# A change to a kernel

A Trainium2 kernel in raw Bass. Each change is traced through the code before it is run; then its result is given, and at the end why.

## The inputs

From the reference program:

~~~python
kernel_name = 'mk_adj_preln_d2_adj_r2_a82a8f'
~~~

The reference program's inputs, by name, type and shape:

~~~text
x: float32 [4096, 256]
adj: float32 [4096, 4096]
L0_gnn_ptr: int32 [33]
L0_gnn_Wq: float32 [256, 256]
L0_gnn_bq: float32 [256]
L0_gnn_Wk: float32 [256, 256]
L0_gnn_bk: float32 [256]
L0_gnn_Wv: float32 [256, 256]
L0_gnn_bv: float32 [256]
L1_gnn_W: float32 [256, 256]
~~~

## The kernel

This version passes the check below. Parts that the changes do not touch are left out, as marked.

~~~python
import math
import concourse.bass as bass
from concourse import mybir
from contextlib import ExitStack
from dataclasses import dataclass
F32 = mybir.dt.float32
BF16 = mybir.dt.bfloat16
F32R = mybir.dt.float32r
I32 = mybir.dt.int32
ALU = mybir.AluOpType
ACT = mybir.ActivationFunctionType
AX = mybir.AxisListType
P = 128
LN_EPS = 1e-5
FAR = -1.0e6
# ... lines 16 to 19 left out
PUSHED_OUT = 1.0e30
UPPER_BANK = (5, 0)
# ... lines 22 to 25 left out
class Step:
# ... lines 27 to 30 left out
    def plus(self, d):
        over = (self.par + d) // 2
        return Step(self.n + d, self.m + over, (self.par + d) % 2, (self.mp + over) % 2)
    def tile(self, half):
        return self.m + half * self.par
def step_at(n):
    return Step(n, n // 2, n % 2, (n // 2) % 2)
def graph_layers_kernel(nc, x, adj, ptr, Wq, bq, Wk, bk, Wv, bv, W, out):
    N, D = x.shape
    T = N // P
    HT = T // 2
    KD = D // P
    CH = 512
    BPC = CH // P
    NG = N // CH
    HALF = N // 2
    HC = HALF // CH
    NPTR = ptr.shape[0]
    QD = 4
    RB = P // QD
    QC = N // QD
    NQ = 4
    CC = QC // NQ
    KB = CC // RB
    PAIRS = HT // 2
    BATCH_END = (PAIRS // 2, PAIRS)
    XW = D + 2
    HALFWAY = HT // 2
    FIRST_CHUNKS = ([(t, q) for t in range(4) for q in range(2)] + [(t, q) for q in range(2, NQ) for t in range(2)]
                    + [(t, q) for t in range(2, 4) for q in range(2, NQ)])
    FIRST = len(FIRST_CHUNKS)
# ... lines 62 to 64 left out
    adj_t = adj.rearrange("(t p) n -> t p n", p=P)
# ... lines 66 to 68 left out
    with ctx:
        def sb(name, shape, dt=F32):
            return ctx.enter_context(nc.sbuf_tensor(name, shape, dt))
        def sem(name):
            return ctx.enter_context(nc.semaphore(name))
        x1_dram = nc.dram_tensor("x1_scratch", [N, XW], F32, kind="Internal").ap()
        x1_pairs = x1_dram.rearrange("(i j p) d -> i p j d", j=2, p=P)[:, :, :, 0:D]
        x1_halves = x1_dram.rearrange("(h s p) d -> s p h d", p=P, h=2)
# ... lines 77 to 104 left out
        tot = sb("tot", [P, 2])
        bn1 = sb("bn1", [P, 2, 6])
        mv1 = sb("mv1", [P, 2, 2])
# ... lines 108 to 116 left out
        size = sb("size", [P, 2, 2])
        norms_in = sb("norms_in", [P, T, 2])
# ... lines 119 to 125 stand in the diff
            return nc.alloc_sbuf_tensor_at(name, shape, dt, offset=region[where] + offset)
        values = place("values", [P, T, XW], "values")
        qx = place("qx", [P, T, XW], "qx")
        graph_row = place("graph_row", [P, N], "graph", dt=BF16)
        xin = place("xin", [P, 2, BPC, D], "adjL", N * 4)
# ... lines 131 to 137 stand in the diff
                words *= n
            first = next(small)
            for _ in range(-(-words // P) - 1):
                next(small)
# ... lines 142 to 160 stand in the diff
        q_lo = place("q_lo", [P, KD, P], "small", stage_at + KD * P * 4, F32R)
        keysU_hi = place("keysU_hi", [P, KD, HALF], "keys", 0, F32R)
        keysU_lo = place("keysU_lo", [P, KD, HALF], "keys", KD * HALF * 4, F32R)
# ... lines 164 to 168 left out
        adjL = place("adjL", [P, 2, N], "adjL")
        adjU = place("adjU", [P, N], "adjU")
# ... lines 171 to 174 left out
        product = place("product", [P, T, XW], "low")
        X_hi = place("X_hi", [P, T, XW], "qx", 0, F32R)
        X_lo = place("X_lo", [P, T, XW], "low", 0, F32R)
# ... lines 178 to 184 stand in the diff
        res = place("res", [P, T, XW], "adjU")
        x1_all = place("x1_all", [P, T, D], "keys")
# ... lines 187 to 189 left out
        BATCH_COLS = [(slice(None), slice(None), slice(first, end)) for first, end in
                      zip((0,) + BATCH_END, BATCH_END)]
        msq_slots = quarters(point_sq[:, 2])
        pair_sq = point_sq[:, 0:2].rearrange("p a (u m) -> p a u m", u=QD)
# ... lines 194 to 199 left out
        adjL_t = adjL[:, :, :].rearrange("p a (t c) -> p a t c", c=P)
# ... lines 201 to 206 left out
        bank = [bank0[:, :], bank12[:, 0:CH], bank12[:, CH:2 * CH], bank34[:, 0:CH], bank34[:, CH:2 * CH],
# ... lines 208 to 235 left out
        s_v = sem("values_copied")
        s_window = sem("adj_upper_window_in")
# ... lines 238 to 244 stand in the diff
        s_seen = sem("waits_carried_for_reduces")
        s_sync_seen = sem("waits_carried_for_addresses")
# ... lines 247 to 252 left out
        s_expL = sem("lower_exp_done")
        s_pT_ps = sem("exp_turned")
        s_pT = sem("turned_exp_copied")
        s_pv = sem("group_of_values_summed")
# ... lines 257 to 263 stand in the diff
        s_pushed = sem("far_part_ready_and_block_pushed_out")
        s_early = sem("early_points_ready")
# ... lines 266 to 278 left out
        s_msq = sem("squares_of_pair_kept")
        s_scale = sem("scales_of_batch_ready")
        s_edge = sem("last_columns_ready")
        s_hi = sem("points_high_ready")
# ... lines 283 to 299 left out
        def wait(eng, s, value):
            if not isinstance(value, int) or value > 0:
                eng.wait_ge(s, value)
# ... lines 303 to 318 left out
        def is_step(s, value):
            n = s.n if isinstance(s, Step) else s
            return isinstance(n, int) and n == value
        def after(s, value):
            n = s.n if isinstance(s, Step) else s
            return not isinstance(n, int) or n > value
# ... lines 325 to 332 left out
        def _(sp):
# ... lines 334 to 350 left out
            def x_pair(s):
                wait(sp, s_x1, 2 * s.n - 2)
# ... lines 353 to 361 stand in the diff
                with nc.allow_non_contiguous_dma(reason="two words of each point"):
                    sp.dma_start(norms_slots[a * RB:(a + 1) * RB, :, m, :], x1_norms[a, m, :, :, D:D + 2])\
                      .then_inc(back, 16)
            def mean_adj(t, to, arrived):
                for a in (0, 2, 1, 3):
                    sp.dma_start(to[a * RB:(a + 1) * RB], adj_q[t, a]).then_inc(arrived, 16)
            sp.wait_ge(s_fast, 1)
            flag = sp.value_load(fast[0:1, 0:1], min_val=0, max_val=1)
            with sp.If(flag > 0):
                sp.dma_start(adjU[:, HALF:N], adj_t[HT][:, HALF:N]).then_inc(s_window, 16)
                sp.dma_start(adjU[:, 0:HALF], adj_t[HT][:, 0:HALF]).then_inc(s_beside, 16)
                sp.dma_start(adjL[:, 0], adj_t[0]).then_inc(s_adjL[0], 16)
                sp.wait_ge(s_v_ps, 2 * NG)
                def step(s):
                    nxt = s.plus(1)
# ... lines 377 to 409 stand in the diff
                    x_pair(s)
                    for slot in range(2):
                        wait(sp, s_pT_ps, (2 * s.n + slot) * NG)
                        sp.dma_start(adjL[:, 0], adj_t[s.tile(HALFWAY) + HT * slot]).then_inc(g_adj, 16)
# ... lines 414 to 420 stand in the diff
            def mean_adj_next(t, par):
                sp.wait_ge(d_turned, place_of(t, NQ - 1) + 1)
# ... lines 423 to 443 left out
        def _(pool):
# ... lines 445 to 468 left out
            def points_whole(pieces):
                pool.wait_ge(s_scale, 1)
                for m, u in pieces:
                    t = u * PAIRS + m
                    always(pool)
                    pool.tensor_scalar(product[:, t, 0:D], product[:, t, 0:D], 0.0, v[8][:, t:t + 1], ALU.add, ALU.mult)
                    pool.drain()
                    pool.tensor_copy(X_hi[:, t, 0:D], product[:, t, 0:D])
# ... lines 477 to 493 stand in the diff
                    last = pool.tensor_tensor(res[:, t, 0:D], res[:, t, 0:D], x1_all[:, t, :], ALU.add)
                    if t % BPC == BPC - 1:
                        last.then_inc(s_out_first, 1)
            with pool.If(flag > 0):
                def stage_pair(s):
                    wait(pool, s_qk, (HC + 1) * s.n)
                    stage(s.tile(HALFWAY) + HT)
                    stage_low(s.tile(HALFWAY))
                def mask_lower(s):
                    low = s.tile(HALFWAY)
                    pool.wait_ge(s_adjL[s.par], turns(s))
                    always(pool)
# ... lines 506 to 518 stand in the diff
                    if is_step(s, HT - 2):
                        points_whole(EARLY_PIECES[:BEFORE_LAST])
# ... lines 521 to 535 left out
            with pool.Else():
                def pair(s):
                    for slot in range(2):
                        wait(pool, g_qk, NG * (2 * s.n + slot))
# ... lines 540 to 545 left out
        def _(pe):
# ... lines 547 to 559 left out
            def turn_h(g, par):
                pe.wait_ge(s_norm, g + 1)
                wait(pe, s_hT, KD * g)
# ... lines 563 to 574 left out
            def project(g, par):
                pe.wait_ge(s_hT, KD * (g + 1))
                for w in range(2):
                    for h in range(KD):
                        i = w * KD + h
                        wait(pe, s_kq, 4 * g + i - 3)
                        if i == 0:
                            wait(pe, s_grow, g)
# ... lines 583 to 622 left out
            def product(s, turned_so_far, b=7):
# ... lines 624 to 725 left out
            with pe.Else():
                pe.wait_ge(s_v, 2 * NG)
                def pair(s):
                    for slot in range(2):
# ... lines 730 to 744 left out
                        for c in range(NG):
# ... lines 746 to 751 left out
                            if c == 0:
                                wait(pe, s_x1, n - 1)
# ... lines 754 to 769 left out
        def _(act):
# ... lines 771 to 773 left out
            def relu_h(g, par):
                act.wait_ge(s_hT_ps, g + 1)
                wait(act, s_v_ps, 2 * g - 2)
                for k in range(KD):
                    act.activation(hT_hi[:, par, k, :], bank[k][:, :], ACT.Relu).then_inc(s_hT_hi, 1)
# ... lines 779 to 796 left out
            def project(g, par):
# ... lines 798 to 803 left out
                act.copy(graph_row[:, g * CH:(g + 1) * CH], bank[2][:, :]).then_inc(s_grow, 1)
            deviation(0)
            for n in range(3):
                act.wait_ge(s_wt_ps, n + 1)
                act.copy(wT_hi[:, n].rearrange("p k d -> p (k d)"), bank[2 + n][:, :]).then_inc(s_wt_hi, 1)
# ... lines 809 to 813 left out
            def cent_copy(s, b=7):
                act.wait_ge(s_cT_ps, s.n + 1)
                act.copy(centT[:, s.mp].rearrange("p k u (h a) c -> p h a (k u) c", a=2)[:, :, s.par],
                         bank[b][:, :].rearrange("p (h n c) -> p h n c", h=2, c=RB)).then_inc(s_cT, 1)
            def cent_squares(s):
                act.wait_ge(s_cent, 2 * s.n + 2)
# ... lines 820 to 826 stand in the diff
                kept = 2 + 2 * s.par
                act.wait_ge(s_mx_ps, s.n + 1)
                always(act)
                for slot in range(2):
                    act.activation(junk[:, 2 + slot], bank[b][:, slot * D:(slot + 1) * D], ACT.Square,
                                   accum_out=sq2[:, kept + slot:kept + slot + 1])
                act.copy(to[:, two, s.m, 0:D], bank[b][:, :].rearrange("p (h d) -> p h d", h=2)).then_inc(s_mx, 1)
                act.drain()
                act.copy(msq_slots[:, two, s.m], sq2[:, kept:kept + 2]).then_inc(s_msq, 1)
            done = [0]
# ... lines 837 to 848 stand in the diff
                act.activation(quarters(v[2][:, :])[c], quarters(v[3][:, :])[c], ACT.Ln, bias=ones[:, 0:1])
                act.activation(quarters(v[5][:, :])[c], quarters(v[3][:, :])[c], ACT.Ln, scale=-1.0,
                               bias=ones[:, 0:1]).then_inc(s_fa, 1)
            def point_tanh(batch):
                c = BATCH_COLS[batch]
                asked()
                act.activation(quarters(v[3][:, :])[c], quarters(v[3][:, :])[c], ACT.Tanh).then_inc(s_fa, 1)
            def adj_high(n, q=0):
                act.wait_ge(d_turned, n + 1)
                wait(act, d_mm, n - 3)
                act.copy(adjT_hi[n_slot(n, q)][:, :, :].rearrange("p k c -> p (k c)"), turned[n_slot(n, q)])\
                   .then_inc(d_hi, 1)
            act.wait_ge(s_fast, 1)
            flag = act.value_load(fast[0:1, 0:1], min_val=0, max_val=1)
            def mean_part():
# ... lines 864 to 869 left out
                def mean_out(t, par):
                    act.wait_ge(d_mm, place_of(t, NQ - 1) + 1)
                    bank_of_t = first_mean_bank[t] if isinstance(t, int) and t < 4 else mean_bank[par]
                    act.copy(res[:, t, :], bank_of_t[:, 0:XW]).then_inc(d_nom, 1)
                def mean_squares(t, odd, ready):
                    kept = 6 * odd
                    act.wait_ge(d_r, ready)
                    act.activation(junk[:, 0], res[:, t, 0:D], ACT.Square, scale=rec[:, bass.ds(t, 1)],
                                   accum_out=sq2[:, kept:kept + 1])
                    act.activation(res[:, t, 0:D], res[:, t, 0:D], ACT.Relu, scale=turn[:, bass.ds(t, 1)])
                    act.drain()
                    act.activation(junk[:, 1], res[:, t, 0:D], ACT.Square, accum_out=sq2[:, kept + 1:kept + 2])
                    act.drain()
# ... lines 883 to 895 stand in the diff
                for t in range(2):
# ... lines 897 to 921 left out
            with act.If(flag > 0):
                def exp_upper_rest(s):
                    act.wait_ge(s_maxU, s.n + 1)
                    act.activation(adjU[:, 0:HALF], adjU[:, 0:HALF], ACT.Exp, scale=2.0 * FAR,
                                   bias=neg_top[:, s.par, 1:2], accum_out=esum[:, s.par, 1, 0:1]).then_inc(s_expB, 1)
                def exp_upper(s):
                    act.activation(scores[:, s.par, :], scores[:, s.par, :], ACT.Exp, scale=2.0,
                                   bias=neg_top[:, s.par, 1:2], accum_out=esum[:, s.par, 1, 1:2]).then_inc(s_expU, 1)
                def exp_own(s):
                    act.wait_ge(s_maxL, s.n + 1)
                    act.activation(own[:, s.par, :], own[:, s.par, :], ACT.Exp, scale=2.0,
                                   bias=neg_top[:, s.par, 0:1], accum_out=esum[:, s.par, 0, 1:2]).then_inc(s_own, 1)
                def exp_lower(s):
                    act.activation(adjL[:, s.par], adjL[:, s.par], ACT.Exp, scale=2.0 * FAR,
                                   bias=neg_top[:, s.par, 0:1], accum_out=esum[:, s.par, 0, 0:1]).then_inc(s_expL, 1)
                def step(s):
                    last_step = is_step(s, HT - 1)
                    for c in range(HC + 1):
# ... lines 940 to 942 left out
                        elif c == 2 and after(s, 2):
# ... lines 944 to 950 stand in the diff
                        width = CH if c < HC else P
                        act.wait_ge(s_pT_ps, (HC + 1) * s.n + c + 1)
                        wait(act, s_pv, (HC + 1) * s.n + c - 1)
                        act.copy(probT[:, b].rearrange("p j c -> p (j c)")[:, 0:width], bank[3 + b][:, 0:width])\
                           .then_inc(s_pT, 1)
                        if c == 2 and not last_step:
# ... lines 957 to 967 stand in the diff
                        cent_copy(s.plus(-1))
                    if not last_step:
                        if after(s, 0):
                            cent_squares(s.plus(-1))
# ... lines 972 to 980 stand in the diff
                exp_lower(step_at(0))
# ... lines 982 to 995 stand in the diff
                    for slot in range(2):
                        n = 2 * s.n + slot
                        act.wait_ge(g_max, n + 1)
                        act.activation(adjL[:, 0, :], adjL[:, 0, :], ACT.Exp, scale=2.0, bias=neg_top[:, s.par, slot:slot + 1],
                                       accum_out=esum[:, s.par, slot, 0:1]).then_inc(g_exp, 1)
                        for c in range(NG):
                            act.wait_ge(s_pT_ps, NG * n + c + 1)
                            wait(act, s_pv, NG * n + c - 1)
# ... lines 1004 to 1011 left out
                act.drain()
# ... lines 1013 to 1024 stand in the diff
            def statistics(g, par):
# ... lines 1026 to 1040 left out
            def low_h(g, par):
                for k in range(KD):
                    dve.wait_ge(s_hT_hi, KD * g + k + 1)
                    dve.scalar_tensor_tensor(out=hT_lo[:, par, k, :], in0=bank[k][:, :], scalar=0.0,
                                             in1=hT_hi[:, par, k, :].bitcast(F32), op0=ALU.max,
# ... lines 1046 to 1052 stand in the diff
            dve.tensor_copy(row_no[:, :], row_no_i[:, :])
            dve.wait_ge(s_ident, 3)
# ... lines 1055 to 1089 left out
            def diagonal(g):
                wait(dve, s_grow_ps, g - 1)
# ... lines 1092 to 1096 left out
            def project(g, par):
# ... lines 1098 to 1102 left out
                if gu >= 0:
                    for h in range(KD):
                        dve.wait_ge(s_kq, 4 * g + KD + h + 1)
                        dve.scalar_tensor_tensor(out=keysU_lo[:, h, gu * CH:(gu + 1) * CH], in0=bank[2 + KD + h][:, :],
                                                 scalar=bqk[:, 1, h:h + 1],
                                                 in1=keysU_hi[:, h, gu * CH:(gu + 1) * CH].bitcast(F32),
                                                 op0=ALU.add, op1=ALU.subtract).then_inc(s_key_lo, 1)
                if g < NG - 1:
                    low_h(g + 1, 1 - par)
                for b in range(2):
                    dve.wait_ge(s_v_ps, 2 * g + b + 1)
                    dve.tensor_tensor(val_v[:, g, 2 * b:2 * b + 2, 0:D], bank[6 + b][:, :].rearrange("p (j d) -> p j d", j=2),
# ... lines 1115 to 1141 stand in the diff
                taken[0] += 1
                dve.wait_ge(s_fa, taken[0])
            def ts(o, a, s1, s2, op0, op1=ALU.bypass):
                last = dve.tensor_scalar(o, a, s1, s2, op0, op1) if s2 is not None else dve.tensor_scalar(o, a, s1, None, op0)
                return last
            def tt(o, a, b, op):
                return dve.tensor_tensor(o, a, b, op)
            def artanh_start(a, t1, t2):
# ... lines 1150 to 1154 left out
                tt(t1, t1, t2, ALU.mult).then_inc(s_f, 1)
# ... lines 1156 to 1174 left out
            Vh = [quarters(a[:, :]) for a in v]
            def points_norms(batch):
                c = BATCH_COLS[batch]
                v0, v3, v4 = (Vh[i][c] for i in (0, 3, 4))
                both, most = pair_sq[:, :, :, c[2]], pair_roots[:, :, :, c[2]]
                function_done()
                dve.reciprocal(v0, quarters(roots[:, 0])[c])
                dve.drain()
                tt(both, most, v0.unsqueeze(1).to_broadcast([P, 2, QD, BATCH_END[batch] - c[2].start]), ALU.mult)
                dve.drain()
# ... lines 1185 to 1204 stand in the diff
                dve.drain()
                tt(v1, most[:, 1], both[:, 0], ALU.mult)
# ... lines 1207 to 1243 stand in the diff
                c = BATCH_COLS[batch]
                v6, v7 = (Vh[i][c] for i in (6, 7))
                dve.drain()
                ts(v7, v6, 1e-15, -1.0, ALU.max, ALU.add)
                dve.drain()
                dve.tensor_copy(quarters(X_hi[:, :, D])[c], v7)
                dve.drain()
                tt(quarters(X_lo[:, :, D])[c], v7, quarters(X_hi[:, :, D])[c].bitcast(F32), ALU.subtract)\
                    .then_inc(s_edge, 1)
            def points_low(m):
                for u in range(QD):
                    t = u * PAIRS + m
                    dve.wait_ge(s_hi, (m - BATCH_END[0]) * QD + u + 1)
                    dve.scalar_tensor_tensor(out=X_lo[:, t, 0:D], in0=product[:, t, 0:D], scalar=v[8][:, t:t + 1],
                                             in1=X_hi[:, t, 0:D].bitcast(F32), op0=ALU.mult,
                                             op1=ALU.subtract).then_inc(s_lo, 1)
            def adj_turn(t, par, q, n):
                early = isinstance(t, int) and t < 4
                if q == 0 and early:
                    dve.wait_ge((d_adj[0], d_adj_1, d_adj[1], d_adj_3)[t], 16 * QD)
                elif q == 0:
                    dve.wait_ge(d_adj[par], 16 * QD * (t // 2) if isinstance(t, int) else 8 * QD * t - 8 * QD * par)
# ... lines 1266 to 1269 left out
            def adj_low(n, q=0):
                hi = adjT_hi[n_slot(n, q)][:, :, :].rearrange("p k c -> p (k c)").bitcast(F32)
                dve.wait_ge(d_hi, n + 1)
                dve.tensor_tensor(adjT_lo[n_slot(n, q)][:, :, :].rearrange("p k c -> p (k c)"), turned[n_slot(n, q)],
                                  hi, ALU.subtract).then_inc(d_lo, 1)
# ... lines 1275 to 1279 left out
            def mean_part():
                def finish_root(c):
                    ts(mean_sq[:, 0, c], mean_sq[:, 1, c], -1.0, 1.0, ALU.mult, ALU.add)
                    dve.drain()
                    ts(mean_sq[:, 0, c], mean_sq[:, 0, c], EPS, None, ALU.max).then_inc(s_f, 1)
# ... lines 1285 to 1302 left out
                def finish_scaled(c):
# ... lines 1304 to 1311 left out
                    ts(V[1][:, c], V[1][:, c], EPS, None, ALU.max).then_inc(s_f, 1)
# ... lines 1313 to 1326 left out
                def mean_scales(t, tiles, ready):
# ... lines 1328 to 1341 left out
                    tt(turn[:, cols], turn[:, cols], rec[:, cols], ALU.mult).then_inc(d_r, tiles)
# ... lines 1343 to 1366 left out
                adj_low(4)
                points_ratio(1)
# ... lines 1369 to 1375 stand in the diff
                points_low(4)
                adj_low(7)
# ... lines 1378 to 1399 left out
            with dve.If(flag > 0):
                def scores_upper(s, between=None):
# ... lines 1402 to 1409 stand in the diff
                                                 in0=adjU[:, HALF + c * CH:HALF + (c + 1) * CH],
                                                 in1=bank[1 + (s.par * (HC + 1) + c) % 2][:, :], scale=1.0,
                                                 scalar=-3.0e38, op0=ALU.add, op1=ALU.max,
                                                 accum_out=mx[:, c:c + 1]).then_inc(s_qk_used, 1)
                def scores_lower(s):
                    dve.drain()
                    dve.wait_ge(s_same, s.n + 1)
                    dve.wait_ge(s_qk, (HC + 1) * s.n + HC + 1)
# ... lines 1418 to 1430 left out
                def maximum_lower(s):
                    dve.wait_ge(s_adjL[s.par], turns(s))
                    dve.wait_ge(s_pushed, s.n + 1)
                    dve.drain()
                    wait(dve, s_pT_ps, (HC + 1) * (s.n - 1))
# ... lines 1436 to 1440 left out
                def sums(s):
                    dve.wait_ge(s_expL, s.n + 1)
                    dve.tensor_tensor(tot[:, :], esum[:, s.par, :, 0], esum[:, s.par, :, 1], ALU.add)
                    dve.drain()
# ... lines 1445 to 1461 stand in the diff
                        scores_lower(s.plus(1))
# ... lines 1463 to 1478 stand in the diff
                maximum_upper(step_at(0))
                maximum_lower(step_at(0))
# ... lines 1481 to 1492 stand in the diff
                    for slot in range(2):
                        n = 2 * s.n + slot
                        dve.wait_ge(g_adj, 16 * n + 16)
                        for c in range(NG):
# ... lines 1497 to 1502 left out
                            dve.tensor_tensor(near_c[:, :], mask_c[:, :], bank[1 + c % 2][:, :], ALU.mult).then_inc(g_qk_used, 1)
# ... lines 1504 to 1523 left out
                        attend(NG * n + NG, s, slot, 5 + slot)
                    centre(s)
# ... lines 1526 to 1532 stand in the diff
                adj_low(0)
# ... lines 1534 to 1554 left out
~~~

## The check

Each version is built for the chip and then run in the instruction-level simulator with its race detector on. The run must end, and the outputs must be finite and agree with the reference within bounds. A version can fail by a data race, a semaphore race, a deadlock, NaN or inf, wrong values, a read of memory that it has not written, or a refusal by the build. The simulator fills memory that was never written with NaN and refuses most reads of bytes that still belong to an earlier tile.

## Change 1, to the kernel above

~~~diff
--- before.py
+++ after.py
@@ -119,7 +119,7 @@
         region, at = {}, -(-nc.sbuf_base // 32) * 32
         for name, size_b in (("keys", 2 * KD * HALF * 4), ("low", HT * XW * 4), ("values", T * XW * 4), ("qx", T * XW * 4),
                              ("graph", N * 2), ("adjL", 2 * N * 4), ("scores", 2 * HALF * 4),
-                             ("adjU", N * 4), ("small", 55 * P * 4)):
+                             ("adjU", N * 4), ("small", 57 * P * 4)):
             region[name] = at
             at += -(-size_b // 32) * 32
         def place(name, shape, where, offset=0, dt=F32):
@@ -131,7 +131,7 @@
         w_raw = place("w_raw", [P, 3, KD, D], "scores")
         counts = place("counts", [P, T, NPTR], "adjU")
         border_eq = place("border_eq", [P, HT, NPTR], "adjL")
-        small = iter(range(0, 55 * P * 4, P * 4))
+        small = iter(range(0, 57 * P * 4, P * 4))
         def place_small(name, shape, dt=F32):
             words = 1
             for n in shape[1:]:
@@ -142,19 +142,17 @@
             return place(name, shape, "small", first, dt)
         probT = place_small("probT", [P, 2, BPC, P])
         xt = place_small("xt", [P, 2, 2, D])
-        x1 = place_small("x1", [P, 2, XW])
+        x1 = place_small("x1", [P, 2, 2, XW])
         cent = place_small("cent", [P, 2, D])
         centT_at = next(small)
-        small = iter(range(centT_at + 2 * KD * QD * P * 4, 55 * P * 4, P * 4))
+        small = iter(range(centT_at + 2 * KD * QD * P * 4, 57 * P * 4, P * 4))
         centT = place("centT", [P, 2, KD, QD, QD, RB], "small", centT_at)
         bv_row = place("bv_row", [P, 2, D], "small", centT_at)
         diag = place("diag", [P, 2, CH], "small", centT_at + 2 * D * 4, BF16)
         own = place_small("own", [P, 2, P])
         same = place_small("same", [P, 2, P])
-        factor = place_small("factor", [P, P])
         far_part = place_small("far_part", [P, P])
         near_part = place_small("near_part", [P, P])
-        pushed = place_small("pushed", [P, P])
         q_low = place_small("q_low", [P, KD, P])
         stage_at = next(small)
         q_hi = place("q_hi", [P, KD, P], "small", stage_at, F32R)
@@ -178,7 +176,7 @@
         adjT_hi = [place(f"adjT_hi{i}", [P, KB, P], "scores", i * KB * P * 4, F32R) for i in range(4)]
         adjT_lo = [place(f"adjT_lo{i}", [P, KB, P], "graph", i * KB * P * 4, F32R) for i in range(2)]
         adjT_lo += [place(f"adjT_lo{2 + i}", [P, KB, P], "values", HT * XW * 4 + i * KB * P * 4, F32R) for i in range(2)]
-        turned_1 = place("turned_1", [P, KB * P], "small", 47 * P * 4)
+        turned_1 = place("turned_1", [P, KB * P], "small", 49 * P * 4)
         turned_3 = place("turned_3", [P, KB * P], "values", HT * XW * 4 + 2 * KB * P * 4)
         adj_1 = place("adj_1", [P, QD, QC], "adjU")
         adj_3 = place("adj_3", [P, QD, QC], "keys")
@@ -238,7 +236,7 @@
         s_beside = sem("adj_upper_rest_in")
         s_adjL = [sem("adj_lower_in0"), sem("adj_lower_in1")]
         s_xt = [sem("x_pair_in0"), sem("x_pair_in1")]
-        s_x1_out = sem("x1_stored")
+        s_x1_out = [sem("x1_stored0"), sem("x1_stored1")]
         s_q = sem("queries_staged")
         s_qk = sem("scores_in_psum")
         s_qk_used = sem("scores_read")
@@ -257,7 +255,6 @@
         s_x1 = sem("x1_ready")
         s_cent = sem("centred_ready")
         s_csq = sem("centred_squared")
-        s_x1_last = [sem("x1_stored_before_last"), sem("x1_stored_last")]
         s_norms = [sem("norms_back0"), sem("norms_back1")]
         s_beside_norms = sem("norms_of_last_step_copied")
         s_same = sem("same_graph_ready")
@@ -353,9 +350,10 @@
                 sp.dma_start(xt[:, s.par], x_halves[s.tile(HALFWAY)]).then_inc(s_xt[s.par], 16)
             def x1_store(s):
                 sp.wait_ge(s_csq, s.n + 1)
-                sp.dma_start(x1_halves[s.tile(HALFWAY)], x1[:, :, :]).then_inc(s_x1_out, 16)
+                sp.dma_start(x1_halves[s.tile(HALFWAY)], x1[:, s.par]).then_inc(s_x1_out[s.par], 16)
             def norms_back(m, stored):
-                sp.wait_ge(s_x1_out, 16 * stored)
+                for half in range(2):
+                    sp.wait_ge(s_x1_out[half], 16 * stored)
                 for a in range(QD):
                     norms_of(m, a, s_norms[1] if isinstance(m, int) and m >= BATCH_END[0] else s_norms[0])
             def norms_of(m, a, back):
@@ -377,33 +375,32 @@
                     if is_step(s, HT - 1):
                         sp.wait_ge(s_expL, HT - 1)
                         mean_adj(0, first_adj[0], d_adj[0])
-                    if not is_step(s, HT - 1):
+                    else:
+                        wait(sp, s_expL, s.n)
+                        sp.dma_start(adjL[:, nxt.par], adj_t[nxt.tile(HALFWAY)]).then_inc(s_adjL[nxt.par], 16)
                         sp.wait_ge(s_qk_used, (HC + 1) * s.n + HC)
                         sp.dma_start(adjU[:, HALF:N], adj_t[nxt.tile(HALFWAY) + HT][:, HALF:N]).then_inc(s_window, 16)
-                        wait(sp, s_expL, s.n)
-                        sp.dma_start(adjL[:, nxt.par], adj_t[nxt.tile(HALFWAY)]).then_inc(s_adjL[nxt.par], 16)
-                    if after(s, 1):
-                        x1_store(s.plus(-2))
-                    x_pair(s)
-                    if not is_step(s, HT - 1):
                         sp.wait_ge(s_expB, s.n + 1)
                         sp.sem_inc(s_sync_seen, 1)
                         sp.dma_start(adjU[:, 0:HALF], adj_t[nxt.tile(HALFWAY) + HT][:, 0:HALF]).then_inc(s_beside, 16)
-                    if s.par == 1 and after(s, 1) and not is_step(s, HT - 1):
-                        norms_back(s.plus(-3).m, s.n - 1)
+                    x_pair(s)
+                    if s.par == 0 and after(s, 3):
+                        norms_back(s.plus(-4).m, s.plus(-4).m + 1)
+                    if after(s, 1):
+                        x1_store(s.plus(-2))
                 steps(sp, step)
                 sp.wait_ge(s_expB, HT)
                 sp.wait_ge(s_qk_used, (HC + 1) * (HT - 1) + HC)
                 mean_adj(1, first_adj[1], d_adj_1)
-                norms_back(PAIRS - 2, HT - 2)
+                norms_back(PAIRS - 2, PAIRS - 1)
                 sp.wait_ge(s_expL, HT)
                 mean_adj(2, first_adj[2], d_adj[1])
-                sp.wait_ge(s_x1_last[0], 16)
-                for a in range(0, QD, 2):
-                    norms_of(PAIRS - 1, a, s_norms[1])
                 sp.wait_ge(s_qk, (HC + 1) * HT)
                 mean_adj(3, first_adj[3], d_adj_3)
-                sp.wait_ge(s_x1_last[1], 16)
+                x1_store(step_at(HT - 2))
+                x1_store(step_at(HT - 1))
+                for half in range(2):
+                    sp.wait_ge(s_x1_out[half], 16 * PAIRS)
             with sp.Else():
                 sp.wait_ge(s_v_ps, 2 * NG)
                 def pair(s):
@@ -414,7 +411,7 @@
                     x1_store(s)
                 steps(sp, pair)
                 for m in range(PAIRS):
-                    norms_back(m, HT)
+                    norms_back(m, PAIRS)
                 sp.wait_ge(s_mx, HT)
                 for t, arrived in enumerate((d_adj[0], d_adj_1, d_adj[1], d_adj_3)):
                     mean_adj(t, first_adj[t], arrived)
@@ -477,17 +474,9 @@
                     pool.drain()
                     pool.tensor_tensor(X_lo[:, t, 0:D], product[:, t, 0:D], X_hi[:, t, 0:D].bitcast(F32),
                                        ALU.subtract).then_inc(s_early, 1)
-            def points_high(m):
-                pool.wait_ge(s_scale, 2)
-                for u in range(QD):
-                    t = u * PAIRS + m
-                    pool.tensor_scalar(X_hi[:, t, 0:D], product[:, t, 0:D], 0.0, v[8][:, t:t + 1], ALU.add,
-                                       ALU.mult).then_inc(s_hi, 1)
             EARLY_PIECES = [(m, u) for m in range(BATCH_END[0]) for u in range(QD)]
             BEFORE_LAST = 6
             def mean_part():
-                for m in range(BATCH_END[0], PAIRS):
-                    points_high(m)
                 pool.wait_ge(s_x1_all, 16 * HT)
                 for t in range(FIRST_BATCH):
                     pool.wait_ge(d_scaled, t + 1)
@@ -506,13 +495,13 @@
                     pool.tensor_scalar(same[:, s.par, :], graph_t[:, low, :], graph_col[:, bass.ds(low, 1)], None,
                                        ALU.is_equal).then_inc(s_same, 1)
                     pool.drain()
-                    pool.tensor_scalar(factor[:, :], same[:, s.par, :], 1.0 - FAR, FAR, ALU.mult, ALU.add)
-                    pool.drain()
                     wait(pool, s_maxL, s.n)
                     always(pool)
-                    pool.tensor_tensor(far_part[:, :], adjL_t[:, s.par, low, :], factor[:, :], ALU.mult)
+                    pool.tensor_scalar(far_part[:, :], same[:, s.par, :], 1.0 - FAR, FAR, ALU.mult, ALU.add)
                     pool.drain()
-                    pool.tensor_copy(adjL_t[:, s.par, low, :], pushed[:, :]).then_inc(s_pushed, 1)
+                    pool.tensor_tensor(far_part[:, :], adjL_t[:, s.par, low, :], far_part[:, :], ALU.mult)
+                    pool.drain()
+                    pool.memset(adjL_t[:, s.par, low, :], PUSHED_OUT).then_inc(s_pushed, 1)
                 def step(s):
                     if not is_step(s, HT - 1):
                         stage_pair(s.plus(1))
@@ -820,7 +809,7 @@
                 always(act)
                 for slot in range(2):
                     last = act.activation(junk[:, slot], cent[:, slot], ACT.Square,
-                                          accum_out=x1[:, slot, D + 1:D + 2])
+                                          accum_out=x1[:, s.par, slot, D + 1:D + 2])
                 last.then_inc(s_csq, 1)
             def product_out(s, b=7, to=product_slots):
                 two = slice(2 * s.par, 2 * s.par + 2)
@@ -837,12 +826,18 @@
             def asked():
                 done[0] += 1
                 act.wait_ge(s_f, done[0])
-            def point_roots(batch):
+            def norm_roots(batch):
                 c = BATCH_COLS[batch]
-                act.wait_ge(s_msq, (2 * BATCH_END[batch]))
                 act.activation(quarters(roots[:, 0])[c], norms_slots[..., 0][c], ACT.Sqrt, bias=ln_eps[:, 0:1])
                 act.activation(quarters(roots[:, 1])[c], norms_slots[..., 1][c], ACT.Sqrt)
+            def product_roots(batch):
+                c = BATCH_COLS[batch]
+                act.wait_ge(s_msq, 2 * BATCH_END[batch])
                 act.activation(quarters(roots[:, 2])[c], msq_slots[c], ACT.Sqrt).then_inc(s_fa, 1)
+            def points_high(m):
+                for u in range(QD):
+                    t = u * PAIRS + m
+                    act.activation(X_hi[:, t, 0:D], product[:, t, 0:D], ACT.Copy, scale=v[8][:, t:t + 1]).then_inc(s_hi, 1)
             def point_logs(batch):
                 c = BATCH_COLS[batch]
                 asked()
@@ -883,13 +878,21 @@
                     act.copy(mean_sq[:, 1:3, t], sq2[:, kept:kept + 2])
                 def mean_scaled(t):
                     act.activation(res[:, t, 0:D], res[:, t, 0:D], ACT.Copy, scale=v[0][:, t:t + 1]).then_inc(d_scaled, 1)
-                point_roots(1)
+                product_roots(1)
                 adj_high(3)
                 point_logs(1)
                 adj_high(4)
                 adj_high(5)
                 point_tanh(1)
-                for n in range(6, FIRST):
+                adj_high(6)
+                act.wait_ge(s_scale, 2)
+                points_high(4)
+                adj_high(7)
+                points_high(5)
+                adj_high(8)
+                points_high(6)
+                points_high(7)
+                for n in range(9, FIRST):
                     adj_high(n)
                     if n > 12:
                         mean_out(n - 13, (n - 13) % 2)
@@ -944,7 +947,6 @@
                             product_out(s.plus(-3))
                         if c == 3 and last_step:
                             cent_squares(s.plus(-1))
-                            x1_store(s.plus(-1))
                         if c == 4 and last_step:
                             adj_high(0)
                         b = (s.par * (HC + 1) + c) % 2
@@ -957,11 +959,14 @@
                             exp_upper_rest(s.plus(1))
                         if c == 3 and not last_step:
                             exp_upper(s.plus(1))
-                    for n, function_of in enumerate((point_roots, point_logs, point_tanh)):
-                        if is_step(s, HT - 6 + n):
-                            if n == 0:
-                                act.wait_ge(s_norms[0], 16 * QD * BATCH_END[0])
-                            function_of(0)
+                    if is_step(s, HT - 6):
+                        act.wait_ge(s_norms[0], 16 * QD * BATCH_END[0])
+                        norm_roots(0)
+                        product_roots(0)
+                    if is_step(s, HT - 5):
+                        point_logs(0)
+                    if is_step(s, HT - 4):
+                        point_tanh(0)
                     if last_step:
                         product_out(s.plus(-3))
                     if after(s, 0):
@@ -972,9 +977,6 @@
                         if not is_step(s, HT - 2):
                             exp_own(s.plus(1))
                             exp_lower(s.plus(1))
-                def x1_store(s):
-                    act.wait_ge(s_csq, s.n + 1)
-                    act.dma_start(x1_halves[s.tile(HALFWAY)], x1[:, :, :]).then_inc(s_x1_last[s.par], 16)
                 exp_upper_rest(step_at(0))
                 exp_upper(step_at(0))
                 exp_own(step_at(0))
@@ -982,14 +984,14 @@
                 steps(act, step)
                 adj_high(1)
                 cent_squares(step_at(HT - 1))
-                x1_store(step_at(HT - 1))
                 cent_copy(step_at(HT - 1), 0)
                 adj_high(2)
                 product_out(step_at(HT - 3))
                 product_out(step_at(HT - 2), 6)
+                act.wait_ge(s_norms[1], 16 * QD * (PAIRS - 1 - BATCH_END[0]))
+                act.wait_ge(s_beside_norms, 2)
+                norm_roots(1)
                 product_out(step_at(HT - 1), 0)
-                act.wait_ge(s_norms[1], 16 * (QD * (PAIRS - BATCH_END[0]) - QD // 2))
-                act.wait_ge(s_beside_norms, 1)
                 mean_part()
             with act.Else():
                 def pair(s):
@@ -1013,12 +1015,14 @@
                 act.copy(product[:, :, 0:D], qx[:, :, 0:D]).then_inc(g_moved, 1)
                 done[0] = 0
                 act.wait_ge(s_norms[0], 16 * QD * BATCH_END[0])
-                point_roots(0)
+                norm_roots(0)
+                product_roots(0)
                 point_logs(0)
                 point_tanh(0)
                 for n in range(3):
                     adj_high(n)
                 act.wait_ge(s_norms[1], 16 * QD * (PAIRS - BATCH_END[0]))
+                norm_roots(1)
                 mean_part()
         @block.vector
         def _(dve):
@@ -1046,7 +1050,6 @@
                                              op1=ALU.subtract).then_inc(s_hT, 1)
             dve.memset(ln_eps[:, :], LN_EPS)
             dve.memset(ones[:, :], 1.0)
-            dve.memset(pushed[:, :], PUSHED_OUT)
             for i in range(HT):
                 dve.memset(borders[:, i:i + 1], float((i + 1) * P))
             dve.wait_ge(s_rows, 1)
@@ -1115,27 +1118,25 @@
                                       bv_row[:, :, :], ALU.add).then_inc(s_v, 1)
             for g in range(NG):
                 project(g, g % 2)
-            def attend(groups, s, slot, b, stored=None):
+            def attend(groups, s, slot, b):
                 dve.wait_ge(s_pv, groups)
                 dve.wait_ge(s_xt[s.par], turns(s))
-                wait(dve, s_x1_out, 16 * s.n if stored is None else 16 * stored)
-                if stored is not None:
-                    dve.wait_ge(s_x1_last[0], 16)
-                dve.scalar_tensor_tensor(out=x1[:, slot, 0:D], in0=bank[b][:, 0:D], scalar=tot[:, slot:slot + 1],
+                wait(dve, s_x1_out[s.par], 16 * s.m)
+                dve.scalar_tensor_tensor(out=x1[:, s.par, slot, 0:D], in0=bank[b][:, 0:D], scalar=tot[:, slot:slot + 1],
                                          in1=xt[:, s.par, slot], op0=ALU.mult, op1=ALU.add).then_inc(s_x1, 1)
             def centre(s):
                 dve.drain()
                 for slot in range(2):
-                    dve.bn_stats(bn1[:, slot, :], x1[:, slot, 0:D])
+                    dve.bn_stats(bn1[:, slot, :], x1[:, s.par, slot, 0:D])
                 dve.drain()
                 for slot in range(2):
                     dve.bn_aggr(mv1[:, slot, :], bn1[:, slot, :])
                 dve.drain()
-                dve.tensor_copy(x1[:, :, D], mv1[:, :, 1])
+                dve.tensor_copy(x1[:, s.par, :, D], mv1[:, :, 1])
                 wait(dve, s_cT_ps, s.n)
                 wait(dve, s_csq, s.n)
                 for slot in range(2):
-                    dve.tensor_scalar(cent[:, slot], x1[:, slot, 0:D], mv1[:, slot, 0:1], 0.0, ALU.subtract, ALU.max)\
+                    dve.tensor_scalar(cent[:, slot], x1[:, s.par, slot, 0:D], mv1[:, slot, 0:1], 0.0, ALU.subtract, ALU.max)\
                        .then_inc(s_cent, 1)
             taken = [0]
             def function_done():
@@ -1185,20 +1186,24 @@
                 ts(v3, both[:, 0], EPS, CLIP, ALU.max, ALU.min).then_inc(s_f, 1)
                 ts(most, both, EPS, None, ALU.max)
                 dve.scalar_tensor_tensor(out=v4, in0=both[:, 1], scalar=EPS, in1=v0, op0=ALU.is_gt, op1=ALU.mult)
-            def points_series(batch):
+            def points_series(batch, first=True, last=True):
                 v3, v6, v7 = (Vh[i][BATCH_COLS[batch]] for i in (3, 6, 7))
                 dve.drain()
-                tt(v6, v3, v3, ALU.mult)
-                dve.drain()
-                ts(v7, v6, 1.0 / 13, None, ALU.mult)
-                for c in (11, 9, 7, 5, 3):
-                    dve.drain()
-                    dve.scalar_tensor_tensor(out=v7, in0=v7, scalar=1.0 / c, in1=v6, op0=ALU.add, op1=ALU.mult)
-                dve.drain()
-                dve.scalar_tensor_tensor(out=v7, in0=v7, scalar=1.0, in1=v3, op0=ALU.add, op1=ALU.mult)
+                if first:
+                    tt(v6, v3, v3, ALU.mult)
+                    dve.drain()
+                    ts(v7, v6, 1.0 / 13, None, ALU.mult)
+                    dve.drain()
+                    dve.scalar_tensor_tensor(out=v7, in0=v7, scalar=1.0 / 11, in1=v6, op0=ALU.add, op1=ALU.mult)
+                    dve.drain()
+                if last:
+                    for c in (9, 7, 5, 3):
+                        dve.scalar_tensor_tensor(out=v7, in0=v7, scalar=1.0 / c, in1=v6, op0=ALU.add, op1=ALU.mult)
+                        dve.drain()
+                    dve.scalar_tensor_tensor(out=v7, in0=v7, scalar=1.0, in1=v3, op0=ALU.add, op1=ALU.mult)
             def points_ratio(batch):
                 c = BATCH_COLS[batch]
-                v1, v3, v6, v7, v8 = (Vh[i][c] for i in (1, 3, 6, 7, 8))
+                v1, v3, v6, v8 = (Vh[i][c] for i in (1, 3, 6, 8))
                 both, most = pair_sq[:, :, :, c[2]], pair_roots[:, :, :, c[2]]
                 dve.drain()
                 dve.reciprocal(both, most)
@@ -1207,37 +1212,41 @@
                 dve.drain()
                 dve.scalar_tensor_tensor(out=v8, in0=v3, scalar=TINY_ARG, in1=v1, op0=ALU.is_lt, op1=ALU.mult)
                 dve.scalar_tensor_tensor(out=v6, in0=v3, scalar=TINY_ARG, in1=v1, op0=ALU.is_ge, op1=ALU.mult)
+            def points_argument(batch):
+                v2, v3, v5, v6, v7, v8 = (Vh[i][BATCH_COLS[batch]] for i in (2, 3, 5, 6, 7, 8))
                 dve.drain()
                 tt(v7, v7, v8, ALU.mult)
-            def points_argument(batch):
-                v2, v3, v5, v6, v7 = (Vh[i][BATCH_COLS[batch]] for i in (2, 3, 5, 6, 7))
-                dve.drain()
                 function_done()
                 tt(v2, v2, v5, ALU.subtract)
                 dve.drain()
                 dve.scalar_tensor_tensor(out=v2, in0=v2, scalar=0.5, in1=v6, op0=ALU.mult, op1=ALU.mult)
                 dve.drain()
                 tt(v3, v2, v7, ALU.add).then_inc(s_f, 1)
-            def points_factor(batch):
+            def points_kept(batch):
                 c = BATCH_COLS[batch]
-                v0, v3, v4, v5, v6, v8 = (Vh[i][c] for i in (0, 3, 4, 5, 6, 8))
-                both = pair_sq[:, :, :, c[2]]
-                dve.drain()
-                tt(v4, v4, both[:, 1], ALU.mult)
+                v4, v5 = (Vh[i][c] for i in (4, 5))
+                dve.drain()
+                tt(v4, v4, pair_sq[:, 1, :, c[2]], ALU.mult)
                 dve.drain()
                 tt(v5, v4, v4, ALU.mult)
                 dve.drain()
                 dve.scalar_tensor_tensor(out=v5, in0=v5, scalar=-0.5, in1=msq_slots[c], op0=ALU.mult, op1=ALU.mult)
+            def points_length(batch):
+                v0, v3, v4, v6 = (Vh[i][BATCH_COLS[batch]] for i in (0, 3, 4, 6))
                 dve.drain()
                 function_done()
                 tt(v6, v3, v3, ALU.mult)
                 tt(v0, v3, v4, ALU.mult)
+            def points_conformal(batch):
+                v5, v6 = (Vh[i][BATCH_COLS[batch]] for i in (5, 6))
                 dve.drain()
                 tt(v6, v6, v5, ALU.mult)
                 dve.drain()
                 ts(v6, v6, 0.5, None, ALU.add)
                 dve.drain()
                 dve.reciprocal(v6, v6)
+            def points_scale(batch):
+                v0, v6, v8 = (Vh[i][BATCH_COLS[batch]] for i in (0, 6, 8))
                 dve.drain()
                 dve.scalar_tensor_tensor(out=v8, in0=v6, scalar=1e-15, in1=v0, op0=ALU.max, op1=ALU.mult).then_inc(s_scale, 1)
             def points_edge(batch):
@@ -1369,7 +1378,10 @@
                 points_argument(1)
                 adj_low(5)
                 first_turn(6)
-                points_factor(1)
+                points_kept(1)
+                points_length(1)
+                points_conformal(1)
+                points_scale(1)
                 adj_low(6)
                 points_edge(1)
                 first_turn(7)
@@ -1402,8 +1414,8 @@
                     dve.wait_ge(s_window, 16 * s.n + 16)
                     wait(dve, s_pT_ps, (HC + 1) * (s.n - 2) + HC)
                     for c in range(HC):
-                        if c == 2 and between is not None:
-                            between()
+                        if c >= 2 and between is not None:
+                            between(c)
                         dve.wait_ge(s_qk, (HC + 1) * s.n + c + 1)
                         dve.sem_inc(s_seen, 1)
                         dve.tensor_tensor_reduce(out=scores[:, s.par, c * CH:(c + 1) * CH],
@@ -1445,17 +1457,32 @@
                     dve.reciprocal(tot[:, :], tot[:, :])
                     dve.drain()
                 def tiles_out(s):
-                    stored = HT - 2 if is_step(s, HT - 1) else None
-                    attend((HC + 1) * s.n + HC, s, 1, UPPER_BANK[s.par], stored)
-                    attend((HC + 1) * s.n + HC + 1, s, 0, 6, stored)
+                    attend((HC + 1) * s.n + HC, s, 1, UPPER_BANK[s.par])
+                    attend((HC + 1) * s.n + HC + 1, s, 0, 6)
                     centre(s)
-                def early_points(s, parts, first):
-                    for n, part in enumerate(parts):
-                        if is_step(s, first + n):
-                            part(0)
+                def early_points(s, c):
+                    if is_step(s, HT - 5) and c == 2:
+                        points_norms(0)
+                    if is_step(s, HT - 5) and c == 3:
+                        points_series(0, last=False)
+                    if is_step(s, HT - 4) and c == 2:
+                        points_series(0, first=False)
+                    if is_step(s, HT - 4) and c == 3:
+                        points_ratio(0)
+                    if is_step(s, HT - 4) and c == HC:
+                        points_argument(0)
+                    if is_step(s, HT - 3) and c == 2:
+                        points_kept(0)
+                        points_length(0)
+                    if is_step(s, HT - 3) and c == 3:
+                        points_conformal(0)
+                    if is_step(s, HT - 3) and c == HC:
+                        points_scale(0)
+                    if is_step(s, HT - 2) and c == 2:
+                        points_edge(0)
                 def step(s):
                     if not is_step(s, HT - 1):
-                        scores_upper(s.plus(1), lambda: early_points(s, (points_norms, points_ratio), HT - 5))
+                        scores_upper(s.plus(1), lambda c: early_points(s, c))
                     if after(s, 0):
                         sums(s.plus(-1))
                     if not is_step(s, HT - 1):
@@ -1463,16 +1490,16 @@
                         maximum_upper(s.plus(1))
                     if after(s, 0):
                         tiles_out(s.plus(-1))
-                    early_points(s, (points_series, points_argument, points_factor, points_edge), HT - 5)
+                    early_points(s, HC)
                     if not is_step(s, HT - 1):
                         maximum_lower(s.plus(1))
-                def norms_beside():
-                    dve.wait_ge(s_csq, HT)
+                def norms_beside(s):
+                    dve.wait_ge(s_csq, s.n + 1)
                     for slot in range(2):
-                        a = 2 * slot + 1
+                        a = 2 * slot + s.par
                         for u in range(QD):
                             last = dve.tensor_copy(norms_slots[a * RB:(a + 1) * RB, u, PAIRS - 1, :],
-                                                   x1[u * RB:(u + 1) * RB, slot, D:D + 2])
+                                                   x1[u * RB:(u + 1) * RB, s.par, slot, D:D + 2])
                     last.then_inc(s_beside_norms, 1)
                 scores_upper(step_at(0))
                 scores_lower(step_at(0))
@@ -1481,12 +1508,13 @@
                 steps(dve, step)
                 first_turn(0)
                 first_turn(1)
+                norms_beside(step_at(HT - 2))
                 adj_low(0)
                 sums(step_at(HT - 1))
                 tiles_out(step_at(HT - 1))
                 first_turn(2)
                 adj_low(1)
-                norms_beside()
+                norms_beside(step_at(HT - 1))
                 mean_part()
             with dve.Else():
                 def pair(s):
@@ -1526,7 +1554,8 @@
                 steps(dve, pair)
                 dve.wait_ge(g_moved, 1)
                 taken[0] = 0
-                for part in (points_norms, points_series, points_ratio, points_argument, points_factor, points_edge):
+                for part in (points_norms, points_series, points_ratio, points_argument, points_kept, points_length,
+                             points_conformal, points_scale, points_edge):
                     part(0)
                 first_turn(0)
                 first_turn(1)
~~~

### Trace

1. Hunks in order.
 - `small` grows from 55 to 57 slots of 512 bytes. `x1` becomes `[P, 2, 2, XW]`; `factor` and `pushed` go; `turned_1` moves to slot 49.
 - `s_x1_out` becomes two semaphores; `s_x1_last` goes.
 - SP: `x1_store` uses `s.par`, `norms_back` waits for both halves, the step is reordered, and the last two stores move here from ACT.
 - Pool: `points_high` goes; the mask builds `far_part` in place and uses `memset`.
 - ACT: roots are split in two; `points_high` is added; the waits before `mean_part` change.
 - DVE: the `pushed` memset goes; `attend` and `centre` use `s.par`; the points chain is cut into more parts; `norms_beside` runs twice.

2. Sizes. `points_high(4)` beside `m in range(BATCH_END[0], PAIRS)` gives PAIRS 8, HT 16, T 32, N 4096, HC 4. The bank split `(h d)` with h=2 gives D 256, KD 2, XW 258, KB 8.

3. Slots of `small`: probT 0-7, xt 8-15, x1 (1032 words) 16-24, cent 25-28, centT 29-44, own 45-46, same 47-48, far 49, near 50, q_low 51-52, q_hi 53-54, q_lo 55-56. That is exactly 57. `turned_1` (8 slots) fills 49-56. The printed regions total 218240 bytes, 1024 more than before. The `sb` tensors below them are largely left out, so no full total can be formed.

4. `turned_1` now covers `far_part`. Could Pool or DVE still use it? `first_turn` runs on DVE after `steps`, hence after `maximum_lower(15)` took the far part behind `dve.wait_ge(s_pushed, s.n + 1)`. Pool's last far write precedes that increment, so the reuse is ordered.

5. `res` spans adjU and 16640 bytes of `small`, up to slot 32. Its tiles 23 to 28 lie over `x1`. Could `mean_out` overwrite `x1` under the store of step 15? SP ends with `sp.wait_ge(s_x1_out[half], 16 * PAIRS)`, and only later feeds adjacency tiles 4 and up. Those reach ACT through DVE, PE and `d_mm`. Tiles 0 to 3 of `res` lie inside adjU, so the late stores are safe.

6. Store counts. `attend` waits `16 * s.m`: step 0 none, step 2 needs 16 (store 0), step 9 needs 64 (stores 1, 3, 5, 7), step 15 needs 112 (up to 13). Store n is therefore landed before store n+2 of the same semaphore can be issued. The Trainium skill's DMA page warns that two DMAs in flight on one semaphore can fill each other's count; here only one is in flight per parity.

7. `norms_back` at even n from 4: m = n/2 - 2, waiting 16(m+1) on both halves. At n=4: stores 0 and 1, issued in SP steps 2 and 3. At n=10: m=3, 64, stores 6 and 7. At n=14: m=5, stores 10 and 11. After the loop m=6 waits 112, stores 12 and 13, issued in steps 14 and 15. No later store has been issued at any of these waits, so the values are exact. `s_norms[1]` receives m=4,5,6, which is 16·4·3, as ACT's wait says. The body of `steps` is left out; the existing `after(s, 2)` with `plus(-3)` already requires the first three steps to be static, and the parity test excludes step 3.

8. SP's reorder: is there a cycle? In step n, `s_expL` n comes from ACT step n-2. `s_qk_used` 5n+4 comes from DVE step n-1. `s_expB` n+1 comes from ACT step n-1 at c==2, after `maximum_upper(n)` in DVE step n-1. `x_pair(n)` needs `tiles_out(n-2)`, DVE step n-1, which needs `x_pair(n-2)` and store n-4, both SP step n-2. `x1_store(n-2)` needs `cent_squares(n-2)`, ACT step n-1. None needs SP step n, so it advances.

9. The earlier `adjL` load has lost the `s_qk_used` wait ahead of it. For n≥1, `s_expL` n means the exponent of tile n-1 finished, and that exponent waits `s_maxL`, after DVE and Pool used the tile. For n=0 the target `adjL[1]` is also `xin` (offset `N * 4`). SP has passed `s_v_ps` 2·NG, and PE had waited `s_norm` for every group before projecting. The last normalisation lines are left out; the printed chain covers the normalised reads.

10. ACT step 10 waits `s_norms[0]` 256, whose last part is SP step 10's `norms_back(3)`. By step 8 SP gets there using only ACT up to step 9, so no cycle. `product_roots(0)` waits `s_msq` 8; `product_out(7)` ran at c==2 of that step.

11. Points chain. DVE step 11, c==2: norms, `s_fa` 1 from ACT step 10. Step 12, end: argument, `s_fa` 2 from ACT step 11. Step 13, c==2: length, `s_fa` 3 from tanh at the end of ACT step 12. Could the last wait stall PE? `scores_upper(14)` has already waited `s_pT_ps` 5·12+4, and the wait has the same one-step lag as `points_norms`. HC is 4, so c==HC is called only at the step's end; no part runs twice.

12. Values. The series runs 1/13, 1/11, then 9, 7, 5, 3, then times v3, with drains between; the second half opens with a drain. `points_ratio` overwrites v6 only after it. `v7*v8` moved into `points_argument`, after a drain, before the sum. tanh rewrites v3 only after `s_f` 2. kept, length, conformal and scale repeat the old order, and edge reads the reciprocal v6. The arithmetic is unchanged.

13. `centre`: `cent` stays single and still waits `s_csq` s.n; `x1[..., D]` is written after `attend`'s store wait, and ACT writes D+1 after `s_cent`.

14. Mask: the first write of `far_part` now lies after `wait(pool, s_maxL, s.n)`, so DVE's earlier use is finished. Drains separate the in-place product and the `memset`, which writes the block only after the read.

15. `points_high` on ACT. `s_scale` 2 orders v[8]; the drain in `product_out` precedes reading `product`; `activation(Copy, scale=[P,1])` is an ordinary SBUF form, with F32R output as `adj_high` has. Its target is `qx`, read earlier by Pool staging; those reads reach ACT through the PE scores. DVE's `points_low` waits `s_hi` before overwriting `product` with `X_lo`.

16. Can it deadlock? ACT runs `adj_high(6)`, after `first_turn(6)`, then `s_scale` 2, which DVE reaches after `adj_low(5)` and `first_turn(6)`. `points_low(4)` waits `s_hi` 4, then `adj_low(7)` follows `points_high(4)` and `adj_high(7)`. `adj_high(8)` needs `first_turn(8)`; a DVE order putting `points_low(6)` ahead of it would be a cycle. Lines from 1378 are left out; the visible order alternates turn, low and `adj_low`.

17. The tail: `norms_beside(14)` waits `s_csq` 15, from ACT's c==3 of step 15, which needs nothing of DVE later than `centre(14)`. `norms_beside(15)` waits 16, after `tiles_out(15)`; ACT's `adj_high(1)` ahead of that needs `first_turn(1)`, already issued. Partitions `a = 2*slot + par` fill all four groups of m=7. `s_beside_norms` 2 precedes `norm_roots(1)`.

18. The other branch: eight stores per parity meet `norms_back(m, PAIRS)`, and `norm_roots(1)` is called before `mean_part`.

19. No fault follows from the printed lines. The riskiest new access is ACT's `points_high`, closed by `act.wait_ge(s_scale, 2)` and `dve.wait_ge(s_hi, ...)`; the left-out order after `adj_low(7)` and the unseen space total remain the doubts. A pass is expected.

Verdict before the run: it passes the check (chance of passing: 80 in 100).

### Result

The version passed the check. It also gave the right result on a Trainium2 chip.

## Why change 1 passed

A near version failed with a semaphore race:

~~~text
SemaphoreRace: SP (I-211) waits for semaphore $132 x1_stored >= 32, which can be met by SP (I-193) (incremented it to 32) and also by SP (I-209) (incremented it to 48): on hardware the wait may pass after either.
~~~

From that version to this one (the hunks that bear on the fault; 2 others are left out):

~~~diff
--- before.py
+++ after.py
@@ -237,5 +237,5 @@
         s_adjL = [sem("adj_lower_in0"), sem("adj_lower_in1")]
         s_xt = [sem("x_pair_in0"), sem("x_pair_in1")]
-        s_x1_out = sem("x1_stored")
+        s_x1_out = [sem("x1_stored0"), sem("x1_stored1")]
         s_q = sem("queries_staged")
         s_qk = sem("scores_in_psum")
@@ -351,7 +351,8 @@
             def x1_store(s):
                 sp.wait_ge(s_csq, s.n + 1)
-                sp.dma_start(x1_halves[s.tile(HALFWAY)], x1[:, s.par]).then_inc(s_x1_out, 16)
+                sp.dma_start(x1_halves[s.tile(HALFWAY)], x1[:, s.par]).then_inc(s_x1_out[s.par], 16)
             def norms_back(m, stored):
-                sp.wait_ge(s_x1_out, 16 * stored)
+                for half in range(2):
+                    sp.wait_ge(s_x1_out[half], 16 * stored)
                 for a in range(QD):
                     norms_of(m, a, s_norms[1] if isinstance(m, int) and m >= BATCH_END[0] else s_norms[0])
@@ -384,13 +385,13 @@
                         sp.dma_start(adjU[:, 0:HALF], adj_t[nxt.tile(HALFWAY) + HT][:, 0:HALF]).then_inc(s_beside, 16)
                     x_pair(s)
+                    if s.par == 0 and after(s, 3):
+                        norms_back(s.plus(-4).m, s.plus(-4).m + 1)
                     if after(s, 1):
                         x1_store(s.plus(-2))
-                    if s.par == 0 and after(s, 3):
-                        norms_back(s.plus(-4).m, s.n - 2)
                 steps(sp, step)
                 sp.wait_ge(s_expB, HT)
                 sp.wait_ge(s_qk_used, (HC + 1) * (HT - 1) + HC)
                 mean_adj(1, first_adj[1], d_adj_1)
-                norms_back(PAIRS - 2, HT - 2)
+                norms_back(PAIRS - 2, PAIRS - 1)
                 sp.wait_ge(s_expL, HT)
                 mean_adj(2, first_adj[2], d_adj[1])
@@ -1120,5 +1122,5 @@
                 dve.wait_ge(s_pv, groups)
                 dve.wait_ge(s_xt[s.par], turns(s))
-                wait(dve, s_x1_out, 16 * s.n - 16)
+                wait(dve, s_x1_out[s.par], 16 * s.m)
                 dve.scalar_tensor_tensor(out=x1[:, s.par, slot, 0:D], in0=bank[b][:, 0:D], scalar=tot[:, slot:slot + 1],
                                          in1=xt[:, s.par, slot], op0=ALU.mult, op1=ALU.add).then_inc(s_x1, 1)
~~~

The easiest place to break was the store of `x1`. With two buffers, the store of step n+1 may start before that of step n has landed.

In the near version both counted on one `s_x1_out`. At SP step 4, `x1_store(s.plus(-2))` came first. `norms_back(s.plus(-4).m, s.n - 2)` then waited for 32 with three stores issued. The message matches: I-193 raises the count to 32, I-209 to 48, and I-211 waits for 32. The instruction-to-store mapping is read from this order.

The passing version waits before issuing store 2, for 16 on each of `s_x1_out[0]` and `s_x1_out[1]`. `wait(dve, s_x1_out[s.par], 16 * s.m)` lets no store of a parity start before the previous one of that parity has landed. The near version's `16 * s.n - 16` likely had the same fault, since store n-1 could be in flight (the message does not name that wait).

The message gives the rule: one wait value must not be reachable by a further increment that is ordered neither after the wait nor after the increments that it counted. The Trainium skill's DMA page gives the chip reason: engine increments of a later DMA can fill an earlier one's count.

The original kernel had one `x1`, and `attend` waited `16 * s.n` (in the last step `16 * stored` and `s_x1_last[0]`), so stores never overlapped; its `norms_back` counted every store already issued on `s_x1_out`.

The trace in hindsight. Steps 6 and 7 decided it: one store in flight per parity, and exact counts at each `norms_back`.

Step 5 is false in one number: "tiles 23 to 28 lie over `x1`". `x1` occupies bytes 24576 to 28703 from the start of `res`, at 1032 bytes a tile, so tiles 23 to 27. The conclusion stands.

Step 2's sizes, step 3's slots and 218240 bytes, and the waits in steps 7, 10 and 11 recount correctly.

Steps 5, 9, 15 and 16 rest partly on left-out lines (feeding of later tiles, last normalisation reads, staging reads, order after `adj_low(7)`). The pass settles the space doubt, and step 16's doubt for this run. The Trainium skill's approximately 208 KiB usable is 212992 bytes, below 218240, yet this version built and ran.

To carry over. When a buffer is doubled so that two DMA stores can be in flight, give each buffer its own completion semaphore, and check at every wait that no later store on that semaphore can already have been issued, unless its increment is ordered after those that the wait counted.
